# Transformer layer with attention, layer norms and top-two routed expert feed-forward

A Trainium2 kernel in raw Bass, and a series of changes to it. Each change is traced through the code, then its result is given.

`attention` runs one software pipeline over the sequences: every engine walks iterations b = -1 to n_seq + 1, and `OFFSET` says which sequence a round serves in iteration b. The tensor queue follows `STEPS`, which is `ORDER` flattened: score products ("pairs"), rounds such as `xT`, `qk`, `v`, `turn` and `proj`, and the `"pv"` products of probabilities with values. Pairs and round pieces take seven PSUM banks in rotation; a bank is free once `s_max`, `s_exp` or `s_free` shows that its earlier content was read, and `emptied` counts the scalar and vector reads of round pieces in the order of `ORDER`. The pool engine splits the operands into high and low parts, adds the half sums into `v`, normalises rows and scatters them to the expert table. `experts` then runs the gated feed-forward over the table and `final_norm` normalises the result, with semaphores as the only order between engines inside each `nc.Block()`.

## The inputs

The reference program's inputs, by name, type and shape:

~~~text
L0_attn_x: float32 [32, 512, 256]
L0_attn_w_qkv: float32 [256, 768]
L0_attn_w_proj: float32 [256, 256]
L0_attn_b_proj: float32 [256]
L0_ffn_Wg: float32 [8, 256]
L0_ffn_W1: float32 [8, 256, 1024]
L0_ffn_W2: float32 [8, 512, 256]
~~~

## The kernel

This version passes the check below. Parts that the changes do not touch are left out, as marked.

~~~python
from contextlib import ExitStack
import concourse.bass as bass
from concourse import mybir
P = 128
TILES = 4
SEQ = P * TILES
DIM = 256
KT = DIM // P
HEADS = 16
HD = DIM // HEADS
GROUPS = 4
HG = HEADS // GROUPS
GP = HG * HD
TERMS = 3
STACK = TERMS * HD
AUG = 2
HALF = P // 2
PAIRS = HG // 2
UNITS = HG * TILES
ALL = GROUPS * UNITS
RING = 8
ROWS = 3
EXPERTS = 8
TOPK = 2
FF = 512
FT = FF // P
SCALE = HD ** -0.5
EPS = 1e-5
ROW = DIM + 4
C_ID, C_DIFF, C_G1, C_E0 = DIM, DIM + 1, DIM + 2, DIM + 3
COL = 32
FAR = 1 << 20
F32 = mybir.dt.float32
F32R = mybir.dt.float32r
BF16 = mybir.dt.bfloat16
U32 = mybir.dt.uint32
ALU = mybir.AluOpType
ACT = mybir.ActivationFunctionType
AX = mybir.AxisListType
ORDER = [
    [0, 1, "xT", 2, "pv", 3],
    [0, "x1T", 1, "pv", "peak3", 2, 3],
    ["logit", 0, 1, "turn1", 2, 3, "pv"],
    [0, 1, "qk0", 2, 3, "pv"],
    [0, 1, "qk1", 2, 3, "logitT", "pv"],
    [0, 1, "peak0", 2, 3, "pv"],
    [0, 1, 2, "pv", "turn2", 3],
    [0, "qk2", 1, 2, 3, "pv"],
    [0, 1, "qk3", 2, 3, "pv"],
    [0, 1, "v0", 2, 3, "pv"],
    [0, "place", "peak1", 1, 2, "turn3", 3, "pv"],
    [0, 1, "oT", 2, "pv", 3],
    [0, 1, "proj0", 2, "pv", 3],
    [0, 1, "proj1", 2, 3, "pv"],
    ["peak2", 0, "turn0", 1, 2, 3, "pv"],
    [0, 1, "v1", 2, 3, "pv"],
]
STEPS = []
for c_, order_ in enumerate(ORDER):
    for step_ in order_:
        if isinstance(step_, int):
            STEPS.append(("pair", c_ // TILES, HG * (c_ % TILES) + step_))
        else:
            STEPS.append(("values" if step_ == "pv" else "round", c_, step_))
NAMES = [step_[2] for step_ in STEPS if step_[0] == "round"]
OFFSETS = {"xT": 1, "qk": 1, "v": 1, "turn": -1, "oT": -1, "proj": -1, "peak": 0,
           "x1T": -2, "logit": -2, "logitT": -2, "place": -2}
OFFSET = {n: OFFSETS[n.rstrip("0123")] for n in NAMES}
OFFSET["turn0"], OFFSET["peak3"] = 0, -1
HALVED = ("xT", "x1T", "oT", "qk", "v")
BY_DVE_KINDS = ("proj", "place", "logitT")
def pieces_of(name):
    return [(name, i) for i in range(2 if name.rstrip("0123") in HALVED else 1)]
PIECES = [piece_ for n_ in NAMES for piece_ in pieces_of(n_)]
BY_DVE = [piece_ for piece_ in PIECES if piece_[0].rstrip("0123") in BY_DVE_KINDS]
BY_ACT = [piece_ for piece_ in PIECES if piece_ not in BY_DVE]
BANKS = 7
TURNS = []
for kind_, where_, which_ in STEPS:
    if kind_ == "pair":
        TURNS += [("rows", where_ * UNITS + which_), ("cols", where_ * UNITS + which_)]
    elif kind_ == "round":
        TURNS += [("round", piece_) for piece_ in pieces_of(which_)]
PLACE = {turn: i for i, turn in enumerate(TURNS)}
def cols_of(s):
    return (s + 2) % 4, -1 if s < 2 else 0
def rows_unit(j):
    return 1 - j % 2, j // (2 * TILES), j % (2 * TILES) // 2
def wait(engine, sem, value):
    if not isinstance(value, int) or value > 0:
        engine.wait_ge(sem, value)
def settle(engine, sem):
    engine.sem_inc(sem, 1)
def wait_emptied(engine, s_free, by_and_value):
    by, value = by_and_value
    wait(engine, s_free[by], value)
class Iteration:
    def __init__(self, pair, odd, n_seq, filling=False):
        self.filling = filling
        self.pair = pair
        self.b = 2 * pair + odd
        self.odd = odd % 2
        self.known = isinstance(pair, int)
        self.n_seq = n_seq
    def on(self, offset):
        return not self.known or 0 <= self.b + offset < self.n_seq
    def counted(self, last, shift, items, offset):
        total = 0
        for c in range(-1, self.b + shift + 1):
            for item in items:
                total += 0 <= c + offset(item) < self.n_seq
                if c == self.b + shift and item == last:
                    return total
        return total
    def full(self, name, shift=0):
        return self.counted(name, shift, NAMES, lambda name: OFFSET[name])
    def emptied(self, name, shift=0, piece=-1):
        last = pieces_of(name)[piece]
        by = int(last in BY_DVE)
        return by, self.counted(last, shift, BY_DVE if by else BY_ACT, lambda piece: OFFSET[piece[0]])
    def pairs(self, offset):
        return (self.pair + (self.odd + offset) // 2) * 16 + 16
    def bank(self, turn):
        return (self.b * len(TURNS) + PLACE[turn]) % BANKS
    def before(self, turn):
        i, ago = PLACE[turn] - BANKS, 0
        while True:
# ... lines 128 to 132 left out
            off = 0 if kind == "rows" else OFFSET[which[0]] if kind == "round" else cols_of(which // UNITS)[1]
            if self.on(off - ago):
                return kind, which, ago
            i -= BANKS
def iterations(engine, n_seq, body, fills=4):
    for b in range(-1, n_seq + 2):
        body(Iteration(b // 2, b % 2, n_seq, 0 <= b < fills))
QUARTERS, BLOCK = P // 32, 32
LOADED = 16 * (QUARTERS + 1)
W_PIECES = 3
# ... lines 143 to 154 left out
    def load(self, engine, e, s_raw):
        for a in range(QUARTERS):
            engine.dma_start(self.raw1[a * BLOCK:(a + 1) * BLOCK], self.w1_rows[e, a]).then_inc(s_raw, 16)
        engine.dma_start(self.raw2, self.w2_rows[e]).then_inc(s_raw, 16)
    def pieces(self, par):
        return [(self.raw1[:, 0], self.w1_hi[par][0], self.w1_lo[par][0]),
                (self.raw1[:, 1], self.w1_hi[par][1], self.w1_lo[par][1]),
                (self.raw2, self.w2_hi[par], self.w2_lo[par])]
def attention(nc, x, w_qkv, w_proj, b_proj, w_gate, x1_dram, table, stacks, probs, weights):
# ... lines 164 to 170 left out
    with ExitStack() as ctx:
        def sb(name, shape, dt=F32):
            return ctx.enter_context(nc.sbuf_tensor(name, shape, dt))
        def psum(name, shape):
            return ctx.enter_context(nc.psum_tensor(name, shape, F32))
        def sem(name):
            return ctx.enter_context(nc.semaphore(name))
# ... lines 178 to 261 left out
        s_full = sem("s_full")
        s_free = [sem("s_free_act"), sem("s_free_dve")]
        s_xhi, s_xlo = sem("s_xhi"), sem("s_xlo")
        s_hi, s_lo = sem("s_hi"), sem("s_lo")
        s_qk, s_v = sem("s_qk"), sem("s_v")
        s_rsum, s_o = sem("s_rsum"), sem("s_o")
        s_bn = sem("s_bn")
# ... lines 269 to 279 left out
        ROUTE = 28
        COUNTED, LED = 15, 16
        block = ctx.enter_context(nc.Block())
        @block.sync
        def _(sp):
# ... lines 285 to 290 left out
            def body(it):
                b = it.b
                for s in range(4):
                    g, off = (s + 1) % 4, 0 if s < 3 else 1
                    if it.on(off):
                        wait(sp, s_cols, (b + (off - 1)) * 64 + (UNITS * (g + 1)))
                        settle(sp, s_waited_sp)
# ... lines 298 to 303 left out
                        for half_ in range(2):
                            part = slice(first + half_ * (GP // 2), first + (half_ + 1) * (GP // 2))
                            for r, (a, c) in enumerate([(hi, hi), (lo, hi), (hi, lo)]):
                                rows = slice(HALF * half_ + HD * r, HALF * half_ + HD * (r + 1))
                                sp.dma_start(q_stack[g][rows].bitcast(F32), a[part, m, :].bitcast(F32)).then_inc(s_stack[g], 16)
                                sp.dma_start(k_stack[g][rows].bitcast(F32), c[part, 2 + m, :].bitcast(F32)).then_inc(s_stack[g], 16)
                    g, off = (s - 1) % 4, 0 if s > 0 else -1
                    if it.on(off):
                        wait_emptied(sp, s_free, it.emptied(f"peak{g}"))
                        for half_ in range(2):
                            rows = slice(HALF * half_ + STACK, HALF * half_ + STACK + AUG)
                            sp.dma_start(q_stack[g][rows].bitcast(F32),
                                         peak_rows[g % 2][half_ * UNITS:(half_ + 1) * UNITS]).then_inc(s_aug[g], 16)
                    if s == 0 and it.on(-2):
                        wait(sp, s_x1, (b - 1) * TILES)
                        settle(sp, s_waited_sp)
                        sp.dma_start(x1_rows[b - 2], row[it.odd][:, :, 0:DIM]).then_inc(s_y, 16)
                    if s == 3 and it.on(2) and not (it.known and b < 0):
                        wait(sp, s_xb, b + 1)
                        settle(sp, s_waited_sp)
                        if it.on(0):
                            sp.wait_ge(s_full, it.full("xT", -1))
                            settle(sp, s_waited_sp)
                        sp.dma_start(xs[it.odd][:].rearrange("p t c -> p (t c)"), x_rows[b + 2]).then_inc(s_x[it.odd], 16)
# ... lines 328 to 340 left out
        def _(pool):
# ... lines 342 to 350 left out
            pool.wait_ge(s_const, 6)
            pool.affine_select(out=ident[:], in_=ident[:], compare_op=ALU.not_equal, fill=1.0, base=0,
                               pattern=[[-1, P]], channel_multiplier=1).then_inc(s_const, 1)
            pool.affine_select(out=before[:], in_=before[:], compare_op=ALU.is_gt, fill=0.0, base=0,
                               pattern=[[1, P]], channel_multiplier=-1).then_inc(s_const, 1)
            pool.wait_ge(s_blank, 1)
            pool.memset(blank[:].bitcast(U32)[:, :, C_ID:C_ID + 1], FAR).then_inc(s_blank, 1)
            for g in range(GROUPS):
                for half_ in range(2):
                    rows = slice(HALF * half_ + 32, HALF * half_ + HALF)
                    if g + half_ == 0:
                        pool.wait_ge(s_blank, 2)
                    else:
                        pool.wait_ge(s_pad, 2 * g + half_)
                    pool.memset(k_stack[g][rows].bitcast(F32), 1.0).then_inc(s_pad, 1)
            pool.wait_ge(s_pad, 2 * GROUPS)
            pool.wait_ge(s_weights, 64)
            def body(it):
                b = it.b
                def add_values(n):
                    wait_emptied(pool, s_free, it.emptied(f"v{n}"))
                    values = v[(it.odd + 1) % 2][:, 2 * n:2 * n + 2, :, 0:HD]
                    pool.tensor_tensor(values, values, v_part[:].rearrange("p (t h d) -> p t h d", t=2, h=HEADS),
                                       ALU.add).then_inc(s_v, 1)
                if it.on(1):
                    for n in range(KT):
                        wait_emptied(pool, s_free, it.emptied("xT"))
                        pool.tensor_copy(x_t_hi[:, n, :], x_t[:, n, :]).then_inc(s_xhi, 1)
                        pool.wait_ge(s_xhi, (b + 1) * KT + (n + 1))
                        pool.tensor_tensor(x_t_lo[:, n, :], x_t[:, n, :], x_t_hi[:, n, :].bitcast(F32),
                                           ALU.subtract).then_inc(s_xlo, 1)
                    par = (it.odd + 1) % 2
                    for n in range(4):
                        wait_emptied(pool, s_free, it.emptied(f"qk{n}"))
                        pool.tensor_tensor(qk[n % 2][:, 0], qk[n % 2][:, 0], qk[n % 2][:, 1], ALU.add).then_inc(s_qk, 1)
                        pool.wait_ge(s_qk, (b + 1) * 4 + (n + 1))
                        pool.tensor_copy(qk_hi[par][:, n, :], qk[n % 2][:, 0]).then_inc(s_hi, 1)
                        pool.wait_ge(s_hi, (b + 1) * 4 + (n + 1))
                        pool.tensor_tensor(qk_lo[par][:, n, :], qk[n % 2][:, 0], qk_hi[par][:, n, :].bitcast(F32),
                                           ALU.subtract).then_inc(s_lo, 1)
                if it.on(1):
                    add_values(0)
                if it.on(-2):
                    pool.wait_ge(s_slot, b - 1)
                    pool.wait_ge(s_fill, (b - 1) * (16 * EXPERTS) if it.filling else 16 * EXPERTS * per)
                    settle(pool, s_waited_pool)
                    for k in range(TOPK):
                        for t in range(TILES):
                            c = k * TILES + t
                            pool.indirect_dma_start(
                                table, bass.IndirectOffsetOnAxis(ap=slot[:, c:c + 1], axis=0), row[it.odd][:, t, :], None,
                                bounds_check=table.shape[0] - 1, oob_is_err=False).then_inc(s_scatter, 16)
                if it.on(-1):
                    pool.wait_ge(s_bn, 8 * b)
                    settle(pool, s_waited_pool)
                    pool.tensor_scalar(var_eps[:], mv[:, :, 1], EPS, None, ALU.add).then_inc(s_pool, 1)
                    pool.wait_ge(s_pool, 2 * b - 1)
                    pool.tensor_tensor(rstd[:], var_eps[:], half[:], ALU.pow).then_inc(s_pool, 1)
                    pool.wait_ge(s_pool, 2 * b)
                    wait(pool, s_scatter, (b - 2) * (16 * TOPK * TILES))
                    wait(pool, s_y, (b - 2) * 16)
                    settle(pool, s_waited_pool)
                    for t in range(0 if it.known and b == n_seq else TILES):
                        pool.tensor_scalar(row[1 - it.odd][:, t, 0:DIM], y[:, t, :], mv[:, t, 0:1], rstd[:, t:t + 1],
                                           ALU.subtract, ALU.mult).then_inc(s_x1, 1)
                if it.on(1):
                    add_values(1)
                if it.on(1):
                    pool.wait_ge(s_x[1 - it.odd], it.pairs(1))
                    if it.on(-1):
                        wait_emptied(pool, s_free, it.emptied("proj1"))
                    pool.tensor_tensor(xb[(it.odd + 1) % 2][:], xs[1 - it.odd][:],
                                       bias[:].rearrange("p (a c) -> p a c", a=1).to_broadcast([P, TILES, DIM]),
                                       ALU.add).then_inc(s_xb, 1)
            iterations(pool, n_seq, body, per)
            pool.wait_ge(s_scatter, 16 * TOPK * TILES * n_seq)
        @block.tensor
        def _(pe):
            pe.wait_ge(s_weights, 64)
            pe.wait_ge(s_const, 8)
            for k in range(KT):
                last = pe.transpose(ps[0][:, k * EXPERTS:(k + 1) * EXPERTS], gate_rows[:, k * P:(k + 1) * P],
                                    ident[0:EXPERTS, 0:EXPERTS])
            last.then_inc(s_gate, 1)
            pe.wait_ge(s_gate, 2)
            pe.wait_ge(s_wqk, 2)
            pe.wait_ge(s_zero, 2)
            def wait_bank(it, turn):
                kind, which, ago = it.before(turn)
                if kind == "rows":
                    wait(pe, s_max, (it.b - ago) * ALL + (which + 1))
                elif kind == "cols":
                    g, off = cols_of(which // UNITS)
                    wait(pe, s_exp, (it.b + (off - ago)) * ALL + (UNITS * g + which % UNITS + 1))
                elif kind == "round":
                    wait_emptied(pe, s_free, it.emptied(which[0], -ago, which[1]))
            def round_(it, name):
                b = it.b
                banks = [ps[it.bank(("round", piece))] for piece in pieces_of(name)]
                ps_m = banks[0]
                for piece in pieces_of(name):
                    wait_bank(it, ("round", piece))
                kind, n = name.rstrip("0123"), int(name[-1]) if name[-1].isdigit() else 0
                def result_of(earlier, shift=0):
                    wait_emptied(pe, s_free, it.emptied(earlier, shift))
                def turn_halves(tiles):
                    for i, tile in enumerate(tiles):
                        for a, bank in enumerate(banks):
                            part = slice(a * HALF, (a + 1) * HALF)
                            last = pe.transpose(bank[0:tile.shape[1], i * HALF:(i + 1) * HALF], tile[part],
                                                ident[part, part])
                    return last
                if kind == "peak":
                    pe.wait_ge(s_parts, (b + OFFSET[name]) * GROUPS + (n + 1))
                    last = pe.transpose(ps_m[0:2 * UNITS, 0:P], peak_parts[n % 2][:].bitcast(F32), ident[:])
                elif kind == "xT":
                    pe.wait_ge(s_x[1 - it.odd], it.pairs(1))
                    last = turn_halves([xs[1 - it.odd][:, t, k * P:(k + 1) * P] for k in range(KT) for t in range(TILES)])
                elif kind == "qk":
                    if n == 0:
                        pe.wait_ge(s_xlo, (b + 1) * KT + KT)
                    for k in range(KT):
                        for p, (w, tok) in enumerate([(w_qk_hi, x_t_hi), (w_qk_hi, x_t_lo), (w_qk_lo, x_t_hi)]):
                            for a, bank in enumerate(banks):
                                part = slice(a * HALF, (a + 1) * HALF)
                                last = pe.matmul(bank[:], w[part, k, n, :], tok[part, k, :], start=k + p == 0,
                                                 stop=(k, p) == (KT - 1, 2))
                elif kind == "v":
                    if n == 0:
                        pe.wait_ge(s_xlo, (b + 1) * KT + KT)
                    for t in range(2):
                        tok = slice((2 * n + t) * P, (2 * n + t + 1) * P)
                        for k in range(KT):
                            for p, (xt, w) in enumerate([(x_t_hi, w_v_hi), (x_t_hi, w_v_lo), (x_t_lo, w_v_hi)]):
                                for a, bank in enumerate(banks):
                                    part = slice(a * HALF, (a + 1) * HALF)
                                    last = pe.matmul(bank[:, t * DIM:(t + 1) * DIM], xt[part, k, tok], w[part, k, :],
                                                     start=k + p == 0, stop=(k, p) == (KT - 1, 2))
                elif kind == "turn":
                    pe.wait_ge(s_pvout, (b + OFFSET[name]) * GROUPS + (n + 1))
                    for t in range(TILES):
                        last = pe.transpose(ps_m[:, t * P:(t + 1) * P], pv[:, t * P:(t + 1) * P], ident[:])
                elif kind == "oT":
                    pe.wait_ge(s_o, (b + OFFSET["oT"]) * GROUPS + GROUPS)
                    last = turn_halves([o[:, t, k * P:(k + 1) * P] for k in range(KT) for t in range(TILES)])
                elif kind == "proj":
                    if n == 0:
                        result_of("oT")
                    for t in range(2):
                        tok = slice((2 * n + t) * P, (2 * n + t + 1) * P)
                        for k in range(KT):
                            last = pe.matmul(ps_m[:, t * DIM:(t + 1) * DIM], o_t[:, k, tok], w_out[:, k, :],
                                             start=k == 0, stop=k == KT - 1)
                elif kind == "x1T":
                    pe.wait_ge(s_x1, (b - 1) * TILES)
                    last = turn_halves([row[it.odd][:, t, k * P:(k + 1) * P] for k in range(KT) for t in range(TILES)])
                elif kind == "logit":
                    result_of("x1T")
                    for h in range(2):
                        for k in range(KT):
                            c = COL * (KT * h + k)
                            last = pe.matmul(ps_m[c:c + COL, 0:2 * P].rearrange("p (c q) -> p c q", c=2), gate_t[:, k, :],
                                             x1_t[:, k, :].rearrange("p (c h q) -> p h c q", c=2, h=2)[:, h],
                                             start=True, stop=True)
                elif kind == "logitT":
                    result_of("logit")
                    for c in range(2):
                        last = pe.transpose(ps_m[:, c * P:(c + 1) * P], logit_t[:, c * P:(c + 1) * P], ident[:])
# ... lines 519 to 523 left out
            def body(it):
                b = it.b
                def pair(s, j):
                    n = s * UNITS + j
                    if it.on(0):
                        if j == 0:
                            pe.wait_ge(s_stack[s], (b + 1) * (16 * 4 * TERMS))
# ... lines 531 to 535 left out
                    g, off = cols_of(s)
                    if it.on(off):
                        if j == 0:
                            pe.wait_ge(s_aug[g], (b + (off + 1)) * 32)
# ... lines 540 to 542 left out
                        pe.matmul(ps[it.bank(("cols", n))][:], k_stack[g][part, h, t * P:(t + 1) * P],
                                  q_stack[g][part, h, :], start=True, stop=True).then_inc(s_cols, 1)
                def values(c):
                    s, t = c // TILES, c % TILES - 1
                    g, off = cols_of(s if t >= 0 else s - 1) if s or t >= 0 else (1, -1)
                    t %= TILES
                    if it.on(off):
                        if t == 0:
                            wait(pe, s_pvout, (b + off) * GROUPS + g)
                            if g == 0:
                                pe.wait_ge(s_v, (b + off) * 2 + 2)
                        pe.wait_ge(s_exp, (b + off) * 64 + (16 * g + HG * (t + 1)))
                        par = (it.odd + off) % 2
                        for h in range(HG):
                            last = pe.matmul(ps_pv[32 * h:32 * h + HD + 1, :], v[par][:, t, HG * g + h, :],
                                             probs[:, (HG * t + h) % RING, :], start=t == 0, stop=t == TILES - 1)
                        last.then_inc(s_pv, 1)
                for kind, where, which in STEPS:
                    if kind == "pair":
                        pair(where, which)
                    elif kind == "values":
                        values(where)
                    elif it.on(OFFSET[which]):
                        round_(it, which)
            iterations(pe, n_seq, body)
        @block.scalar
        def _(act):
            def body(it):
                b = it.b
                def copy_out(out, in_):
                    act.copy(out, in_).then_inc(s_free[0], 1)
                def by_half(x_t, a):
                    return x_t[:].rearrange("p k (t a q) -> p a (k t) q", a=2, q=HALF)[:, a]
                def empty(name):
                    banks = [ps[it.bank(("round", piece))] for piece in pieces_of(name)]
                    kind, n = name.rstrip("0123"), int(name[-1]) if name[-1].isdigit() else 0
                    if kind == "peak":
# ... lines 580 to 582 left out
                        else:
                            wait(act, s_aug[n + 2], beta * 32)
                    elif kind == "xT":
                        wait(act, s_xlo, b * KT + KT)
                    elif kind == "v":
                        wait(act, s_v, (b + 1) * 2 + n)
                    elif kind == "qk":
                        wait(act, s_lo, (b + 1) * 4 + (n - 1))
# ... lines 591 to 598 left out
                    elif kind == "v":
                        copy_out(v[(it.odd + 1) % 2][:, 2 * n:2 * n + 2, :, 0:HD],
                                 banks[0][:].rearrange("p (t h d) -> p t h d", t=2, h=HEADS))
                        copy_out(v_part[:], banks[1][:])
                    elif kind == "logit":
                        copy_out(logit_t[:], banks[0][:, 0:2 * P])
                    elif kind == "turn":
                        copy_out(pv_t[:], banks[0][:])
                    else:
                        for a in range(2):
                            copy_out(by_half({"xT": x_t, "x1T": x1_t, "oT": o_t}[kind], a),
                                     banks[a][:].rearrange("p (i q) -> p i q", q=HALF))
                def exponential(s, j):
                    g, off = cols_of(s)
                    if it.on(off):
                        if j % HG == 0:
                            wait(act, s_pv, (b + off) * 16 + (4 * g + j // HG - 1))
# ... lines 616 to 618 left out
                def values_out(s):
                    g, off = cols_of(s - 1) if s else (1, -1)
                    if it.on(off):
                        act.wait_ge(s_pv, (b + off) * 16 + (4 * g + 4))
                        before_ = {0: ("turn0", -1), 1: ("turn1", 0), 2: ("turn2", 0), 3: ("turn3", 0)}[s]
                        if (b + off) * 4 + g > 0:
                            act.wait_ge(s_full, it.full(*before_))
                        act.copy(pv[:], ps_pv[:]).then_inc(s_pvout, 1)
                for kind, where, which in STEPS:
                    if kind == "pair":
# ... lines 629 to 643 left out
        def _(dve):
# ... lines 645 to 669 left out
            def body(it):
                b = it.b
                def full(name):
                    dve.wait_ge(s_full, it.full(name))
                def turn(name, g):
                    beta = b + OFFSET[name]
                    dve.wait_ge(s_free[0], it.emptied(name)[1])
                    dve.reciprocal(rsum[:], pv_t[:].rearrange("p (u d) -> p u d", d=32)[:, :, HD]).then_inc(s_rsum, 1)
                    dve.wait_ge(s_rsum, beta * GROUPS + (g + 1))
                    dve.tensor_tensor(
# ... lines 680 to 683 left out
                def project(n):
# ... lines 685 to 690 left out
                    dve.tensor_tensor(y[:, tt, :], ps[bank][:].rearrange("p (t c) -> p t c", t=2),
                                      xb[(it.odd + 1) % 2][:, tt, :], ALU.add).then_inc(s_free[1], 1)
                def statistics(n):
                    wait_emptied(dve, s_free, it.emptied(f"proj{n}"))
                    for t in (2 * n, 2 * n + 1):
                        dve.bn_stats(stats[:, t, :], y[:, t, :]).then_inc(s_bn, 1)
                def aggregates(n):
                    dve.wait_ge(s_bn, (b - 1) * 8 + (4 * n + 2))
                    settle(dve, s_waited_dve)
                    for t in (2 * n, 2 * n + 1):
                        dve.bn_aggr(mv[:, t, :], stats[:, t, :]).then_inc(s_bn, 1)
                link_no = [0]
                def linked():
                    dve.wait_ge(s_route, (b - 2) * ROUTE + link_no[0])
                def link(ins):
                    link_no[0] += 1
                    ins.then_inc(s_route, 1)
                def route_top():
                    full("logitT")
                    bank = it.bank(("round", ("logitT", 0)))
                    halves = ps[bank][:, 0:2 * P].rearrange("p (t k e) -> p t e k", t=TILES, k=KT)
                    dve.tensor_reduce(logit[:], halves[:, :, 0:EXPERTS, :], AX.X, ALU.add).then_inc(s_free[1], 1)
                    wait_emptied(dve, s_free, it.emptied("logitT"))
                    settle(dve, s_waited_dve)
                    for t in range(TILES):
                        link(dve.max(top[:, t, :], logit[:, t, :]))
                def route_experts():
                    linked()
                    settle(dve, s_waited_dve)
                    for t in range(TILES):
                        link(dve.max_index(top_i[:, t, :], top[:, t, :], logit[:, t, :]))
                def route_chosen():
                    linked()
                    link(dve.tensor_copy(chosen[:], top_i[:, :, 0:TOPK].rearrange("p t k -> p k t")))
                def route_hot():
                    linked()
                    link(dve.tensor_tensor(
                        hot[:], number[:].rearrange("p (a e) -> p a e", a=1).to_broadcast([P, TOPK * TILES, EXPERTS]),
                        chosen[:].rearrange("p k (t a) -> p (k t) a", a=1).to_broadcast([P, TOPK * TILES, EXPERTS]),
                        ALU.is_equal))
                def route_both():
                    linked()
                    link(dve.tensor_tensor(both[:], hot[:, 0:TILES, :], hot[:, TILES:, :], ALU.add))
                def route_count(t):
                    linked()
                    link(dve.tensor_tensor(count[:, t, :], count[:, t - 1, :], both[:, t - 1, :], ALU.add))
                def route_total():
                    linked()
                    link(dve.tensor_tensor(row_count[:], count[:, TILES - 1, :], both[:, TILES - 1, :], ALU.add))
                    link(dve.tensor_tensor(lead[:], top[:, :, 1], top[:, :, 0], ALU.subtract))
                def route_place():
                    full("place")
                    bank = it.bank(("round", ("place", 0)))
                    base = ps[bank][:, 0:EXPERTS].rearrange("p (a e) -> p a e", a=1).to_broadcast([P, TILES, EXPERTS])
                    dve.tensor_tensor(pos_all[:], count[:], base, ALU.add).then_inc(s_free[1], 1)
                    link(dve.tensor_tensor(carry[:], carry[:], row_count[:], ALU.add))
                def route_own():
                    wait_emptied(dve, s_free, it.emptied("place"))
                    for k in range(TOPK):
                        link(dve.tensor_tensor(hot_pos[:, k * TILES:(k + 1) * TILES, :],
                                               hot[:, k * TILES:(k + 1) * TILES, :], pos_all[:], ALU.mult))
                def route_pos():
                    linked()
                    link(dve.tensor_reduce(pos[:], hot_pos[:], AX.X, ALU.add))
                def route_slots():
                    linked()
                    link(dve.tensor_scalar(over[:], pos[:], float(cap), float(FAR), ALU.is_ge, ALU.mult))
                    link(dve.scalar_tensor_tensor(slot_f[:], chosen[:].rearrange("p k t -> p (k t)"), float(cap),
                                                  pos[:], ALU.mult, ALU.add))
                def route_sum():
                    wait(dve, s_scatter, (b - 2) * (16 * TOPK * TILES))
                    settle(dve, s_waited_dve)
                    linked()
                    link(dve.tensor_tensor(slot[:], slot_f[:], over[:], ALU.add))
                def route_gates(n):
# ... lines 766 to 774 left out
                    else:
# ... lines 776 to 778 left out
                        linked()
                        dve.tensor_scalar(token[:], token[:], float(SEQ), None, ALU.add).then_inc(s_slot, 1)
                norm = {(3, 4): (statistics, 0), (3, 5): (aggregates, 0),
                        (3, 8): (statistics, 1), (3, 9): (aggregates, 1)}
# ... lines 783 to 840 left out
def experts(nc, table, weights, x1_dram):
# ... lines 842 to 846 left out
    WIDTH = DIM // QUARTERS
    chunk_x = table[:, 0:DIM].rearrange("(n b j) (a c) -> n a j b c", b=SEQ // BLOCK, j=BLOCK, a=QUARTERS)
    chunk_meta = table[:, DIM:ROW].rearrange("(n t p) c -> n p t c", p=P, t=TILES)
    with ExitStack() as ctx:
        def sb(name, shape, dt=F32):
            return ctx.enter_context(nc.sbuf_tensor(name, shape, dt))
        def psum(name, shape):
            return ctx.enter_context(nc.psum_tensor(name, shape, F32))
        def sem(name):
            return ctx.enter_context(nc.semaphore(name))
# ... lines 857 to 892 left out
        ADDED = 16 * TILES
        class Chunk:
            def __init__(self, e, par, lead, half, odd, last=False):
                self.e, self.par, self.lead, self.half, self.odd, self.last = e, par, lead, half, odd, last
                self.n = half * 2 + odd
                self.first = isinstance(half, int) and self.n == 0
                self.final_expert = isinstance(e, int) and e == EXPERTS - 1
# ... lines 900 to 920 left out
            def load_rows(odd, n):
                for a in range(QUARTERS):
                    sp.dma_start(quarters[odd][a * BLOCK:(a + 1) * BLOCK], chunk_x[n, a]).then_inc(s_rows[odd], 16)
                sp.dma_start(meta_rows[odd][:], chunk_meta[n]).then_inc(s_rows[odd], 16)
# ... lines 925 to 940 left out
        def _(pool):
            def add_out(buf, n):
                pool.wait_ge(s_scaled, n * TILES + TILES)
                wait(pool, s_add, n * ADDED)
                settle(pool, s_waited_pool)
                for t in range(TILES):
                    pool.indirect_dma_start(
                        x1_dram, bass.IndirectOffsetOnAxis(ap=token[buf][:, t:t + 1], axis=0), out[buf][:, t, :], None,
                        bounds_check=n_tokens - 1, oob_is_err=False, compute_op=ALU.add).then_inc(s_add, 16)
            def body(k):
                if not k.first:
# ... lines 952 to 963 left out
        def _(pe):
# ... lines 965 to 986 left out
            def body(k):
                if k.lead and not k.odd:
                    wait(pe, s_w, k.e * W_PIECES)
                pe.wait_ge(s_xlo, k.n * KT + KT)
                hidden(k, 0)
                hidden(k, 1)
# ... lines 993 to 1000 left out
            def high_x(buf, n):
                for k in range(KT):
                    act.wait_ge(s_turn, n * KT + (k + 1))
                    act.copy(x_hi[buf][:, k, :], turned[:, k, :]).then_inc(s_xhi, 1)
            def gelu(c, f):
                act.wait_ge(s_hid, c.n * FT + (f + 1))
                act.activation(act_in[f % 2][:], ps_hid[f % 2][:, 0, :], ACT.Gelu).then_inc(s_gelu, 1)
            def high_h(c, f):
                if f == 0:
                    wait(act, s_out, c.n - 1)
                act.wait_ge(s_mul, c.n * FT + (f + 1))
                act.copy(h_hi[c.odd][:, f, :], hid[f % 2][:]).then_inc(s_hhi, 1)
            def scale(buf, n):
                act.wait_ge(s_out, n + 1)
                act.wait_ge(s_meta, n + 1)
                wait(act, s_add, n * ADDED - ADDED)
                for t in range(TILES):
                    act.activation(out[buf][:, t, :], ps_out[:, t, :], ACT.Copy,
                                   scale=gate[buf][:, t:t + 1]).then_inc(s_scaled, 1)
# ... lines 1020 to 1036 left out
        def _(dve):
            dve.memset(expert_no[:], -1.0).then_inc(s_eno, 1)
            def turn(buf, n, loads):
                dve.wait_ge(s_rows[buf], loads)
                wait(dve, s_xlo, n * KT)
                for k in range(KT):
                    dve.transpose(turned[:, k, :].rearrange("p (b j) -> p b j", j=BLOCK),
                                  quarters[buf][:, :, k * BLOCK:(k + 1) * BLOCK]).then_inc(s_turn, 1)
            def low_x(buf, n):
                for k in range(KT):
                    dve.wait_ge(s_xhi, n * KT + (k + 1))
                    dve.tensor_tensor(x_lo[buf][:, k, :], turned[:, k, :], x_hi[buf][:, k, :].bitcast(F32),
                                      ALU.subtract).then_inc(s_xlo, 1)
            def product(c, f):
                dve.wait_ge(s_gelu, c.n * FT + (f + 1))
                wait(dve, s_hlo, c.n * FT + (f - 1))
                dve.tensor_tensor(hid[f % 2][:], ps_hid[f % 2][:, 1, :], act_in[f % 2][:],
                                  ALU.mult).then_inc(s_mul, 1)
            def low_h(c, f):
                dve.wait_ge(s_hhi, c.n * FT + (f + 1))
                dve.tensor_tensor(h_lo[c.odd][:, f, :], hid[f % 2][:], h_hi[c.odd][:, f, :].bitcast(F32),
                                  ALU.subtract).then_inc(s_hlo, 1)
            def meta(c):
                if c.lead and not c.odd:
                    dve.wait_ge(s_eno, c.e + 1)
                    dve.tensor_scalar(expert_no[:], expert_no[:], 1.0, None, ALU.add).then_inc(s_eno, 1)
                dve.wait_ge(s_eno, c.e + 2)
                wait(dve, s_scaled, c.n * TILES - TILES)
# ... lines 1065 to 1087 left out
def final_norm(nc, y_dram, out_dram):
    RING_Y = 4
# ... lines 1090 to 1092 left out
    with ExitStack() as ctx:
        def sb(name, shape, dt=F32):
            return ctx.enter_context(nc.sbuf_tensor(name, shape, dt))
        def sem(name):
            return ctx.enter_context(nc.semaphore(name))
# ... lines 1098 to 1113 left out
        def rings(engine, body):
            for r in range(RING_Y):
                body(r, r, 0)
            with engine.Fori(1, n_chunks // RING_Y) as q:
                for r in range(RING_Y):
                    body(q * RING_Y + r, r, q)
        block = ctx.enter_context(nc.Block())
        @block.sync
        def _(sp):
            def body(i, r, q):
                wait(sp, s_norm, i * TILES - (RING_Y - 1) * TILES)
                if not isinstance(i, int):
                    settle(sp, s_waited_sp)
                sp.dma_start(y[r][:].rearrange("p t c -> p (t c)"), y_rows[i]).then_inc(s_in[r], 16)
            rings(sp, body)
        @block.scalar
        def _(act):
            def body(i, r, q):
                act.wait_ge(s_norm, i * TILES + TILES)
                settle(act, s_waited_act)
                act.dma_start(out_rows[i], z[r][:].rearrange("p t c -> p (t c)")).then_inc(s_store[r], 16)
            rings(act, body)
            for r in range(RING_Y):
                act.wait_ge(s_store[r], 16 * (n_chunks // RING_Y))
        @block.gpsimd
        def _(pool):
            pool.memset(half[:], -0.5).then_inc(s_half, 1)
            pool.wait_ge(s_half, 1)
            def body(i, r, q):
                pool.wait_ge(s_bn, i * 8 + 8)
                wait(pool, s_norm, i * TILES - (RING_Y - 1) * TILES)
                settle(pool, s_waited_pool)
                pool.tensor_scalar(var_eps[r][:], mv[r][:, :, 1], EPS, None, ALU.add).then_inc(s_eps, 1)
                pool.wait_ge(s_eps, i + 1)
                pool.tensor_tensor(rstd[r][:], var_eps[r][:], half[:], ALU.pow).then_inc(s_rstd, 1)
# ... lines 1149 to 1151 left out
            def statistics(i, r, q):
                dve.wait_ge(s_in[r], q * 16 + 16)
                for t in range(TILES):
                    dve.bn_stats(stats[r][:, t, :], y[r][:, t, :]).then_inc(s_bn, 1)
                for t in range(TILES):
                    dve.wait_ge(s_bn, i * 8 + (t + 1))
                    settle(dve, s_waited_dve)
                    dve.bn_aggr(mv[r][:, t, :], stats[r][:, t, :]).then_inc(s_bn, 1)
            def normalise(i, r, q):
                dve.wait_ge(s_rstd, i + 1)
                wait(dve, s_store[r], q * 16)
                for t in range(TILES):
                    dve.tensor_scalar(z[r][:, t, :], y[r][:, t, :], mv[r][:, t, 0:1], rstd[r][:, t:t + 1],
                                      ALU.subtract, ALU.mult).then_inc(s_norm, 1)
# ... lines 1166 to 1176 left out
def transformer_layer(nc, x, w_qkv, w_proj, b_proj, w_gate, w1, w2, out):
    n_tokens = x.shape[0] * x.shape[1]
    cap = n_tokens * TOPK * 5 // 4 // EXPERTS
    x1 = nc.dram_tensor("x1", [n_tokens, DIM], F32).ap()
    table = nc.dram_tensor("expert_rows", [EXPERTS * cap, ROW], F32).ap()
    with ExitStack() as ctx:
        stacks = [ctx.enter_context(nc.sbuf_tensor(f"stack{i}", [P, PAIRS, SEQ], F32R)) for i in range(2 * GROUPS)]
        w2_buf = ctx.enter_context(nc.sbuf_tensor("w2_buf", [P, 4, FT * DIM], F32R))
        probs = ctx.enter_context(nc.sbuf_tensor("probs", [P, RING, SEQ], F32))
# ... lines 1186 to 1189 left out
_INS = ["L0_attn_x", "L0_attn_w_qkv", "L0_attn_w_proj", "L0_attn_b_proj", "L0_ffn_Wg", "L0_ffn_W1", "L0_ffn_W2"]
def kernel(**inputs):
# ... lines 1192 to 1196 left out
    for name in _INS:
        a = _np.ascontiguousarray(inputs[name])
        arrays[f"in_{name}"] = a
        args.append(nc.dram_tensor(f"in_{name}", a.shape, mybir.dt.from_np(a.dtype), kind="ExternalInput").ap())
    shape = inputs["L0_attn_x"].shape
    args.append(nc.dram_tensor("out_0", shape, F32, kind="ExternalOutput").ap())
# ... lines 1203 to 1206 left out
~~~

## The check

Each version is built for the chip and then run in the instruction-level simulator with its race detector on. The run must end, and the outputs must be finite and agree with the reference within bounds. A version can fail by a data race (a PSUM bank conflict among them), a semaphore race, a deadlock, NaN or inf, wrong values, a read of memory that it has not written, or a refusal by the build. The simulator fills memory that was never written with NaN and refuses most reads of bytes that still belong to an earlier tile.

## Change 1, to the kernel above

~~~diff
--- before.py
+++ after.py
@@ -476,8 +476,6 @@
                                 last = pe.matmul(bank[:], w[part, k, n, :], tok[part, k, :], start=k + p == 0,
                                                  stop=(k, p) == (KT - 1, 2))
                 elif kind == "v":
-                    if n == 0:
-                        pe.wait_ge(s_xlo, (b + 1) * KT + KT)
                     for t in range(2):
                         tok = slice((2 * n + t) * P, (2 * n + t + 1) * P)
                         for k in range(KT):
~~~

The change removes the tensor engine's wait on `s_xlo` ahead of round `v0`, so the `v` rounds issue with no `s_xlo` wait of their own. Two things are to be checked: whether an earlier wait on the tensor queue covers both slices of `x_t_hi` and `x_t_lo` in every iteration that runs `v0`, and whether those buffers keep the same sequence's tokens until `v1` has read them.

`STEPS` follows `ORDER` row by row; `"qk0"` stands in row 3 and `"v0"` in row 9. Both have `OFFSET` 1, so `elif it.on(OFFSET[which])` admits them in the same iterations. Round `qk0` keeps `pe.wait_ge(s_xlo, (b + 1) * KT + KT)`: 2 for b = -1, 4 for b = 0. The pool raises `s_xlo` once per slice, two per sequence, and each subtraction follows a wait on `s_xhi` for its high slice. The count covers both slices of both buffers, and `v0` issues behind that wait on the same queue.

The buffers are next written in iteration b + 1, behind `wait_emptied(pool, s_free, it.emptied("xT"))`. That count needs the scalar copies of banks that the next `xT` transposes fill. Those transposes stand in row 0, behind `v1` in row 15 of iteration b. The Trainium skill's page "TensorE: Matmul & The Clock Gate" states that matmuls complete in program order and that a transpose is a matmul. `v1` has finished reading before the pool overwrites either buffer.

Verdict: it passes the check.

Result: the version passed the check.

## Change 2, to the kernel above

~~~diff
--- before.py
+++ after.py
@@ -388,8 +388,6 @@
                         pool.wait_ge(s_hi, (b + 1) * 4 + (n + 1))
                         pool.tensor_tensor(qk_lo[par][:, n, :], qk[n % 2][:, 0], qk_hi[par][:, n, :].bitcast(F32),
                                            ALU.subtract).then_inc(s_lo, 1)
-                if it.on(1):
-                    add_values(0)
                 if it.on(-2):
                     pool.wait_ge(s_slot, b - 1)
                     pool.wait_ge(s_fill, (b - 1) * (16 * EXPERTS) if it.filling else 16 * EXPERTS * per)
@@ -414,7 +412,11 @@
                         pool.tensor_scalar(row[1 - it.odd][:, t, 0:DIM], y[:, t, :], mv[:, t, 0:1], rstd[:, t:t + 1],
                                            ALU.subtract, ALU.mult).then_inc(s_x1, 1)
                 if it.on(1):
-                    add_values(1)
+                    for n in range(2):
+                        wait_emptied(pool, s_free, it.emptied(f"v{n}"))
+                        values = v[(it.odd + 1) % 2][:, 2 * n:2 * n + 2, :, 0:HD]
+                        pool.tensor_tensor(values, values, v_part[:].rearrange("p (t h d) -> p t h d", t=2, h=HEADS),
+                                           ALU.add).then_inc(s_v, 1)
                 if it.on(1):
                     pool.wait_ge(s_x[1 - it.odd], it.pairs(1))
                     if it.on(-1):
~~~

The change moves the `v0` addition on the pool queue from before the scatter to after the `row` writes, directly ahead of the `v1` addition. Two things are to be checked: whether the pool's waits on `s_slot`, `s_bn`, `s_scatter` and `s_y` can all be met before this `s_v` increment, and whether `v_part` keeps the `v0` partial sums until the pool has added them.

In iteration b the `v0` addition raises `s_v` to 2b + 3. The tensor engine's wait for group 0, `(b + off) * 2 + 2` with off = 0, needs only 2b + 2, from the iteration before. The scalar wait `(b + 1) * 2 + n` needs 2b + 3 for `v1`, in row 15. The pool's waits draw on rounds of earlier rows. `s_slot` follows `place` in row 10, whose bank, seven turns after `v0`'s second piece, is freed by `copy_out(v_part[:], banks[1][:])`, not by the addition. `s_bn` reaches 8 * b through `proj0` and `proj1` in rows 12 and 13, with `aggregates` 1 at (3, 9). `s_scatter` and `s_y` ask for b - 2 sequences, whose rows the pool wrote and scattered in earlier iterations. All can be met first.

The next writer of `v_part` is the scalar copy of `v1`, which waits for 2b + 3, exactly the `v0` addition's increment. The new loop takes n = 0 before n = 1, so the `v0` partial sums stay until they are added.

Verdict: it passes the check.

Result: the version passed the check.

## Change 3, to the kernel above

This one passes the check and is taken as given; later changes start from it.

~~~diff
--- before.py
+++ after.py
@@ -38,21 +38,21 @@
 ACT = mybir.ActivationFunctionType
 AX = mybir.AxisListType
 ORDER = [
-    [0, 1, "xT", 2, "pv", 3],
-    [0, "x1T", 1, "pv", "peak3", 2, 3],
-    ["logit", 0, 1, "turn1", 2, 3, "pv"],
-    [0, 1, "qk0", 2, 3, "pv"],
-    [0, 1, "qk1", 2, 3, "logitT", "pv"],
-    [0, 1, "peak0", 2, 3, "pv"],
-    [0, 1, 2, "pv", "turn2", 3],
-    [0, "qk2", 1, 2, 3, "pv"],
+    [0, 1, "xT", 2, 3, "pv"],
+    [0, 1, "x1T", 2, 3, "pv"],
+    [0, 1, "turn1", "peak3", 2, 3, "pv"],
+    [0, 1, "qk0", 2, 3, "logit", "pv"],
+    [0, 1, "qk1", 2, 3, "pv"],
+    [0, 1, "peak0", "logitT", 2, 3, "pv"],
+    [0, 1, "turn2", 2, 3, "pv"],
+    [0, 1, "qk2", 2, 3, "pv"],
     [0, 1, "qk3", 2, 3, "pv"],
-    [0, 1, "v0", 2, 3, "pv"],
-    [0, "place", "peak1", 1, 2, "turn3", 3, "pv"],
-    [0, 1, "oT", 2, "pv", 3],
-    [0, 1, "proj0", 2, "pv", 3],
+    [0, 1, "v0", 2, 3, "place", "pv"],
+    [0, 1, "turn3", "peak1", 2, 3, "pv"],
+    [0, 1, "oT", 2, 3, "pv"],
+    [0, 1, "proj0", 2, 3, "pv"],
     [0, 1, "proj1", 2, 3, "pv"],
-    ["peak2", 0, "turn0", 1, 2, 3, "pv"],
+    [0, 1, "turn0", "peak2", 2, 3, "pv"],
     [0, 1, "v1", 2, 3, "pv"],
 ]
 STEPS = []
~~~

## Change 4, on top of change 3

~~~diff
--- before.py
+++ after.py
@@ -41,13 +41,13 @@
     [0, 1, "xT", 2, 3, "pv"],
     [0, 1, "x1T", 2, 3, "pv"],
     [0, 1, "turn1", "peak3", 2, 3, "pv"],
+    [0, 1, "v0", 2, 3, "pv"],
     [0, 1, "qk0", 2, 3, "logit", "pv"],
+    [0, 1, "logitT", "peak0", 2, 3, "pv"],
+    [0, 1, "turn2", 2, 3, "pv"],
     [0, 1, "qk1", 2, 3, "pv"],
-    [0, 1, "peak0", "logitT", 2, 3, "pv"],
-    [0, 1, "turn2", 2, 3, "pv"],
     [0, 1, "qk2", 2, 3, "pv"],
-    [0, 1, "qk3", 2, 3, "pv"],
-    [0, 1, "v0", 2, 3, "place", "pv"],
+    [0, 1, "qk3", 2, 3, "place", "pv"],
     [0, 1, "turn3", "peak1", 2, 3, "pv"],
     [0, 1, "oT", 2, 3, "pv"],
     [0, 1, "proj0", 2, 3, "pv"],
@@ -381,6 +381,8 @@
                                            ALU.subtract).then_inc(s_xlo, 1)
                     par = (it.odd + 1) % 2
                     for n in range(4):
+                        if n == 1:
+                            add_values(0)
                         wait_emptied(pool, s_free, it.emptied(f"qk{n}"))
                         pool.tensor_tensor(qk[n % 2][:, 0], qk[n % 2][:, 0], qk[n % 2][:, 1], ALU.add).then_inc(s_qk, 1)
                         pool.wait_ge(s_qk, (b + 1) * 4 + (n + 1))
@@ -388,8 +390,6 @@
                         pool.wait_ge(s_hi, (b + 1) * 4 + (n + 1))
                         pool.tensor_tensor(qk_lo[par][:, n, :], qk[n % 2][:, 0], qk_hi[par][:, n, :].bitcast(F32),
                                            ALU.subtract).then_inc(s_lo, 1)
-                if it.on(1):
-                    add_values(0)
                 if it.on(-2):
                     pool.wait_ge(s_slot, b - 1)
                     pool.wait_ge(s_fill, (b - 1) * (16 * EXPERTS) if it.filling else 16 * EXPERTS * per)
~~~

The change moves round `v0` ahead of `qk0`, shifts neighbouring rounds, and places the pool's `add_values(0)` between its `qk0` and `qk1` work. Two things are to be checked: whether the pool, scalar and tensor queues can all advance with `add_values(0)` ahead of `qk1`, and whether every `values` matmul reading the older sequence in `v[(it.odd + 1) % 2]` finishes before `copy_out` writes that buffer.

The pool now takes `qk0`, `add_values(0)`, then `qk1`; the tensor queue has `v0` in row 3, `qk0` in row 4, `qk1` in row 7. The scalar copy of `v0` waits for `s_v` at (b + 1) * 2, which the previous iteration's two additions supply, so the queues advance.

Take b = 1. Round `v0` serves sequence 2 and fills tiles 0 and 1 of `v[0]`. In row 5 `values` has s = 1, t = 0, so `cols_of(1)` gives g = 3, off = -1: it reads sequence 0 from `v[0]`, tile 0; row 6 reads tile 1. Both stand behind row 3, so `copy_out` does not wait for them. The pool's addition waits for `qk0` and `v0` to be emptied, rounds of rows 4 and 3. Neither count covers row 5's matmul, which waits on `s_exp`. Its read and the pool's write of `v[0]` are unordered.

The copy also destroys values still needed. Row 4's first `cols` product reuses its bank, seven turns later, so that fault is ordered and shows only in the outputs, after the race.

Verdict: it fails with a data race.

Result: the version failed with a data race.

~~~text
RaceCondition: Single-core race (core 0)
WRITE(v0) without proper synchronization with prior op READ(v0) which is PE instruction #484, but this WRITE is only synchronized with PE instructions through #466.
Prior Instruction I-6000 :  PE Matmult wait:S[s_exp]>=52 out=[dt.float32@ps_pv_set:[[512, 17], [1, 512]]] in=[dt.float32@probs_set:[[4096, 128], [1, 512]], dt.float32@v0_set+204:[[1088, 128], [1, 17]]] start_tensor_calc=True stop_tensor_calc=False tile_size=(128, 32) tile_position=(0, 0) 
Current Instruction I-2861 :  PL TensorTensor wait:S[s_free_act]>=38 out=[dt.float32@v0_set:[[1088, 128], [17, 32], [1, 16]]] in=[dt.float32@v0_set:[[1088, 128], [17, 32], [1, 16]], dt.float32@v_part_set:[[512, 128], [1, 512]]] op=AluOpType.add  update:S[s_v]++1
~~~

## Change 5, on top of change 3

~~~diff
--- before.py
+++ after.py
@@ -476,8 +476,6 @@
                                 last = pe.matmul(bank[:], w[part, k, n, :], tok[part, k, :], start=k + p == 0,
                                                  stop=(k, p) == (KT - 1, 2))
                 elif kind == "v":
-                    if n == 0:
-                        pe.wait_ge(s_xlo, (b + 1) * KT + KT)
                     for t in range(2):
                         tok = slice((2 * n + t) * P, (2 * n + t + 1) * P)
                         for k in range(KT):
~~~

The change removes the `s_xlo` wait that the tensor engine makes before the `v0` matmuls, under the reordered `ORDER`. Two things are to be checked: whether `x_t_hi` and `x_t_lo` stay unchanged from their completion until the `v1` matmuls have read them, and whether `STEPS` puts a wait for the same `s_xlo` count ahead of `v0` in every iteration where `v0` runs.

The pool writes `x_t_hi` and `x_t_lo` under `if it.on(1)`, each slice behind `wait_emptied(pool, s_free, it.emptied("xT"))`. For the following sequence that count includes the scalar copies of the two banks filled by iteration b + 1's `xT` transposes, in row 0. `"v1"` stands in row 15 of iteration b, ahead of them on the tensor queue. By the Trainium skill's page "TensorE: Matmul & The Clock Gate", a transpose is a matmul and matmuls complete in program order, so filled `xT` banks mean that the `v1` matmuls have read their operands. The tokens stay until then.

In the version it starts from, `"qk0"` is in row 3 and `"v0"` in row 9. `OFFSETS` gives both 1, so the same test `it.on(OFFSET[which])` admits both or neither. At n = 0 the `qk` branch still issues `pe.wait_ge(s_xlo, (b + 1) * KT + KT)`, which is 2(b + 2). The pool raises `s_xlo` twice per sequence, each time after the matching high slice passed its `s_xhi` wait. Row 9 therefore issues with all four slices written.

Verdict: it passes the check.

Result: the version passed the check.
